# A change to a kernel

A Trainium2 kernel in raw Bass. Each change is traced through the code before it is run; then its result is given, and at the end why.

## The inputs

The reference program's inputs, by name, type and shape:

~~~text
x: float32 [2, 1024, 256]
ctx_1024: float32 [2, 154, 256]
L0_xattn_Wq: float32 [256, 256]
L0_xattn_b_q: float32 [256]
L0_xattn_Wk: float32 [256, 256]
L0_xattn_b_k: float32 [256]
L0_xattn_Wv: float32 [256, 256]
L0_xattn_b_v: float32 [256]
L0_xattn_Wo: float32 [256, 256]
L0_xattn_b_o: float32 [256]
L0_ffn_fast_b: float32 [16, 16]
L0_ffn_w_fc: float32 [1024, 256]
L0_ffn_w_proj: float32 [256, 1024]
L0_ffn_u: float32 [1024, 16]
L0_ffn_v: float32 [16, 256]
L0_ffn_gate: float32 []
L1_xattn_wq_w: float32 [256, 256]
L1_xattn_wk_w: float32 [256, 256]
L1_xattn_wv_w: float32 [256, 256]
L1_xattn_dense_w: float32 [256, 256]
L1_xattn_wq_b: float32 [256]
L1_xattn_wk_b: float32 [256]
L1_xattn_wv_b: float32 [256]
L1_xattn_dense_b: float32 [256]
L1_ffn_w_queries: float32 [256, 256]
L1_ffn_keys: float32 [4, 128, 2, 32]
L1_ffn_down_embed: float32 [4096, 256]
L1_ffn_up_embed: float32 [4096, 256]
L1_ffn_w_gate: float32 [512, 256]
L1_ffn_w_up: float32 [512, 256]
L1_ffn_w_down: float32 [256, 512]
L2_xattn_Wq: float32 [256, 256]
L2_xattn_Wk: float32 [256, 256]
L2_xattn_Wv: float32 [256, 256]
L2_xattn_Wo: float32 [256, 256]
L2_ffn_gate_weight: float32 [8, 256]
L2_ffn_w_gate: float32 [8, 128, 256]
L2_ffn_w_up: float32 [8, 128, 256]
L2_ffn_w_down: float32 [8, 256, 128]
L2_ffn_ws_gate: float32 [256, 256]
L2_ffn_ws_up: float32 [256, 256]
L2_ffn_ws_down: float32 [256, 256]
L3_xattn_Wq: float32 [256, 256]
L3_xattn_bq: float32 [256]
L3_xattn_Wk: float32 [256, 256]
L3_xattn_bk: float32 [256]
L3_xattn_Wv: float32 [256, 256]
L3_xattn_bv: float32 [256]
L3_xattn_Wo: float32 [256, 256]
L3_xattn_bo: float32 [256]
L3_ffn_Wg: float32 [256, 8]
L3_ffn_We: float32 [8, 256, 256]
L3_ffn_be: float32 [8, 256]
~~~

## The kernel

This version passes the check below. Parts that the changes do not touch are left out, as marked.

~~~python
from contextlib import ExitStack
from itertools import groupby
import concourse.bass as bass
import numpy as np
from concourse import mybir
FP, BF, U32 = mybir.dt.float32, mybir.dt.bfloat16, mybir.dt.uint32
ALU, ACT, AX = mybir.AluOpType, mybir.ActivationFunctionType, mybir.AxisListType
P = 128
B, T, D = 2, 1024, 256
S = 154
H, DH = 16, 16
KT = D // P
NCH, CH = 4, 512
TI = CH // P
SR = S - P
SP_ = 160
G4 = 4
EPS = 1e-5
HID0, RANK = 1024, 16
NKEY, TOPK, PH, NEXP1, INTER = 128, 8, 4, 4096, 512
E2, M2 = 8, 10
E3 = 8
U = SP_ // 16
EXT = T + SP_
TOPC = 6
RING, GRP = 20, 4
SLOTS = RING // GRP
NG = PH * TOPK // GRP
UNITS = TI * NG
BANDS, PAR = 4, 2
SWAP = [lane ^ 1 for lane in range(32)]
MAX_UNITS = [(i, g) for i in range(TI) for g in range(2)]
NU = len(MAX_UNITS)
ATTN_PACK = dict(wk=KT * D, wv=KT * D, bk=2, bv=D, wq=KT * D, bq=2, wo=KT * D, bo=D)
CORR_PACK = ATTN_PACK
FFN0_PACK = dict(fc=8 * D, proj=2 * HID0, ut=HID0, v=D, fbt=RANK, gate=1)
FFN1_PACK = dict(wq=KT * D, keys=2 * 512, wg=KT * INTER, wu=KT * INTER, wd=4 * D)
FFN2_PACK = dict(gu=M2 * KT * 2 * P, down=M2 * D, gate=KT * E2)
FFN3_PACK = dict(we=KT * E3 * D, wo=2 * KT * D, gate=KT * E3, be=D)
HALF = P // 2
CONST_PACK = dict(ident=P, mask8=8, padrow=1, parity=PAR, iota8=8, selh=2 * 32, valid=SP_)
LATE_PACK = dict(iota=T, ctxr=KT * B * SP_)
F2_EARLY = 6 * KT * 2 * P
def columns(pack):
    at, out = 0, {}
    for name, n in pack.items():
        out[name] = slice(at, at + n)
        at += n
    return out, at
A_ORDER = ((0, 0), (0, 1), (1, 0), (1, 1), (0, 2), (0, 3), (1, 2), (1, 3), (2, 0), (2, 1), (2, 2), (2, 3))
POS = {chunk: k for k, chunk in enumerate(A_ORDER)}
KV_AFTER = {1: (1, 0), 5: (1, 1), 7: (2, 0), 9: (2, 1)}
RUNS = [[k for k, _ in run] for _, run in groupby(enumerate(A_ORDER), lambda at: at[1][0])]
PIECES = [A_ORDER[run[0]][0] for run in RUNS] + [3]
PIECE_AT = [n for n, run in enumerate(RUNS) for _ in run]
# ... lines 56 to 70 stand in the diff
TERN_STEPS = (4, 8, 2)
def plan():
    todo, shared, fronts, same = {}, [], [], {}
    def add(engine, item, dur, *first, land=0.0):
        dur = DUR[engine].get(item[0], dur) if engine in DUR else dur
        if (engine, item[0]) == ("PE", "y2") and item[2] == 8:
            dur *= 1.8
        first = [f if f[0] in todo else (f, SIGNAL) for f in first if f]
        if item[0] not in ("ld", "in"):
            if (engine, item[0]) in same:
                n = same[engine, item[0]]
                first.append((n, -todo[n][2]))
            same[engine, item[0]] = (engine, item)
        assert all(f in todo for f, _ in first), (item, first)
        todo[engine, item] = (dur, first, land)
        return engine, item
    banks, parts, small = [None], [None], [None, None]
    use = dict(xa=None, xta=None, xtf=None, x1=None)
    for n, t in dict(ctx=9.0, kv=12.0, const=13.0, x0=15.0, q=17.0, x=24.0, f0=33.0, o=36.0, f1=48.0).items():
        add("SP", ("in", n), 0.1, land=t)
    ld = {(n, 0): ("SP", ("in", n)) for n in ("kv", "q", "o")}
    def load(what, n, land, *first):
        ld[what, n] = add("SP", ("ld", what, n), 0.1, *first, land=land)
    def kv(layer, b):
        item = (layer, b)
        shared.append(("kv",) + item)
        old = (layer - 1, 2 * b + 1) if layer else None
        k1 = add("PE", ("kv",) + item, 3.6, ld["kv", layer], ("SP", ("in", "ctx")), ("SP", ("in", "const")), banks[0])
        k2 = add("ACT", ("kv",) + item, 0.9, k1, parts[0])
        k3 = add("DVE", ("kv",) + item, 7.5 if layer == 2 else 5.0, k2, old and ("PE", ("w",) + old + (G4 - 1,)),
                 ld["rope", 0 if b == 0 else 2] if layer == 2 else None)
        banks[0] = parts[0] = k3
        return k3
    def front(tgt, layer, c, *ready):
        item, f = (tgt, layer, c), len(fronts)
        fronts.append(item)
        shared.append(("X",) + item)
        n1 = add("DVE", ("N1",) + item, 2.7, small[f % 2], *ready)
        n2 = add("ACT", ("N2",) + item, 0.8, n1)
        n3 = add("DVE", ("N3",) + item, 1.3, n2)
        if (tgt, layer) == ("f", 1):
            free = ("DVE", ("mu", UNITS * (c - 1) - 1)) if c >= 2 else None
        else:
            free = use["xa"]
        n4 = add("ACT", ("N4",) + item, 2.4, n3, free, use["x1"])
        small[f % 2] = n4
        xt = "xta" if tgt in ("a", "q") or (tgt, c % 2) == ("z", 1) else "xtf"
        x1 = add("PE", ("X",) + item, 1.3, n4, banks[0], ("SP", ("in", "const")), use[xt])
        use["x1"] = x1
        if (tgt, layer) != ("f", 1):
            use["xa"] = x1
        x2 = add("ACT", ("X",) + item, 1.25, x1, use["ix"] if xt == "xtf" and "ix" in use else None)
        banks[0] = x2
        return x2
    def queries(layer, c, xt, k):
        item = (layer, c)
        shared.append(("Q",) + item)
        q1 = add("PE", ("Q",) + item, 3.6, xt, ld["q", PIECE_AT[k]])
        use["xta"] = q1
        old = k >= 2 and ("PE", ("r",) + A_ORDER[k - 2] + (1,))
        if layer < 2:
            banks[0] = add("ACT", ("Q",) + item, 1.3, q1, old)
        else:
            banks[0] = add("DVE", ("Q",) + item, 5.0, q1, old, ld["rope", c])
        return banks[0]
    def attention(layer, c, k, keys_in, queries_in):
        def pe(kind, dur, *at_and_first, n=()):
            return add("PE", (kind, layer, c) + n, dur, *at_and_first)
        def on(engine, kind, *n):
            return engine, (kind, layer, c) + n
        before = A_ORDER[k - 1] if k else None
        for u in range(NU):
            p = pe("p1", 0.8, *((on("DVE", "p1", u - 1),) if u else
                                 (queries_in, keys_in, before and ("DVE", ("y",) + before + (TI - 1,)))), n=(u,))
            top = add("DVE", ("p1", layer, c, u), 1.5, p)
        p = pe("mt", 0.9, top)
        last = add("ACT", ("mt", layer, c), 0.6, p)
        for g in range(2):
            for par in range(PAR):
                p = pe("s", 1.6, last, g and on("ACT", "w", 0), g and on("ACT", "w", 1), n=(g, par))
# ... lines 151 to 163 left out
        if layer < 2:
            bias = add("POOL", ("bo", layer, c), 3.0, (("ACT", ("N4", "a", layer, c)), BIAS_LATER), ld["o", PIECE_AT[k]])
# ... lines 166 to 171 left out
    def ffn0(c, xt, prev):
        for m in range(8):
            p = add("PE", ("h0", c, m), 1.7, xt, *prev, c == 0 and ("ACT", ("tern", 3, 7)), m > 1 and ("ACT", ("h0", c, m - 2)),
                    m and ("PE", ("h0", c, m - 1)))
            sq = add("ACT", ("h0", c, m), 1.3, p)
        use["xtf"] = p
        for i in range(TI):
            p = add("PE", ("y0", c, i), 3.2, sq, i > 1 and ("DVE", ("y0", c, i - 2)), i and ("PE", ("y0", c, i - 1)))
            out = add("DVE", ("y0", c, i), 0.43, p)
        return (out,)
    def ffn1(c, xt, prev):
        p = add("PE", ("q1", c), 3.3, xt, ("SP", ("in", "f1")), *prev)
        done = add("ACT", ("q1", c), 1.25, p)
        for i in range(TI):
            p = add("PE", ("sm1", c, i), 0.8, done)
            top = add("DVE", ("sm1", c, i), 5.3, p)
            p = add("PE", ("gu1", c, i), 3.4, top)
            a = add("ACT", ("gu1", c, i), 0.9, p)
            done = add("DVE", ("gu1", c, i), 0.7, a)
        use["xtf"] = p
        t1 = add("DVE", ("tk1", c), 6.0, top, done)
        a = add("ACT", ("tk1", c), 0.3, t1)
        for n in range(4):
            t2 = add("DVE", ("ix1", c, n), (4.4, 3.6, 3.6, 1.9)[n], a, c >= 2 and ("DVE", ("ga", UNITS * (c - 1) - 1)))
        use["ix"] = t2
        for i in range(TI):
            p = add("PE", ("y1", c, i), 1.7, done, i > 1 and ("DVE", ("y1", c, i - 2)), i and ("PE", ("y1", c, i - 1)))
            out = add("DVE", ("y1", c, i), 0.43, p)
        for g in range(UNITS * c, UNITS * (c + 1)):
            first, back, last = g % NG == 0, g - SLOTS, g % NG == NG - 1
            f = add("POOL", ("gf", g), 4.0, t2, back >= 0 and ("POOL", ("ad", back)), back >= 0 and ("DVE", ("ad", back)),
                    land=LAND)
            m = add("DVE", ("mu", g), 1.3, f, g and ("DVE", ("mu", g - 1)))
            a = add("ACT", ("th", g), 2.5, m, g >= 4 and ("DVE", ("ew", g - 4)))
            e = add("DVE", ("ew", g), 0.45, a, g >= 4 and ("ACT", ("sc", g - 4)))
            s = add("ACT", ("sc", g), 0.5, e)
            add("DVE", ("ad", g), 1.65, e, out, g and ("DVE", ("ad", g - 1)))
            p = add("POOL", ("ad", g), 0.8, s, g and ("POOL", ("ad", g - 1)), first and g and ("DVE", ("ga", g - 1)))
            if last:
                add("DVE", ("ga", g), 0.45, p, ("DVE", ("ad", g)))
        return out, t2
    def ffn2(c, xt, prev):
        p = add("PE", ("lg2", c), 1.3, xt, ld["f2a", 0], *prev)
        s = add("ACT", ("lg2", c), 0.6, p)
        route = add("DVE", ("lg2", c), 5.5, s)
        free, done, behind = s, [], 2 if c == LAST else 1
        def down(r, *first):
# ... lines 219 to 223 left out
            p = add("PE", ("y2", c, e), 3.4 if e == 8 else 1.8, done[r + 1], *first)
            out = add("DVE", ("y2", c, e), 2.0, p, route)
# ... lines 226 to 228 left out
        for q, m in enumerate(GUS):
            p = add("PE", ("gu2", c, m), 3.4, free, m >= 6 and ld["f2b", 0], (p, 0.0))
            s = add("ACT", ("gu2", c, m), 0.62, p)
            done.append(add("DVE", ("gu2", c, m), 0.7, s, c == LAST and q >= 7 and ("PE", ("y2", c, OUTS[max(q - 8, 0)]))))
# ... lines 233 to 238 left out
        use["xtf"] = ("PE", ("gu2", c, 7))
        return (out,)
    ring_free = ("DVE", ("ga", UNITS * NCH - 1))
    def kv3():
        shared.append(("K3",))
        p = add("PE", ("K3",), 5.2, ld["kv", 3], banks[0])
        k = banks[0] = add("ACT", ("K3",), 1.6, p, ring_free)
        shared.append(("V3",))
        p = add("PE", ("V3",), 5.2, ld["late", 0], banks[0])
        v = banks[0] = add("ACT", ("V3",), 1.4, p, ring_free)
        stored = add("SP", ("vw",), 0.4, v, land=2.2)
        return k, add("SP", ("vr",), 1.6, (stored, 0.0), land=4.0)
    def queries3(c, space):
        xt = front("q", 3, c, x_ready[3, c])
        shared.append(("Q3", c))
        p = add("PE", ("q3", c), 3.7, xt, ld["q", len(PIECES) - 1], banks[0])
        use["xta"] = p
        banks[0] = add("ACT", ("q3", c), 1.6, p, space)
        return banks[0]
    kv_in = {(0, 0): kv(0, 0)}
    xt = front("a", 0, 0, ("SP", ("in", "x0")))
    q_in = queries(0, 0, xt, 0)
    kv_in[0, 1] = kv(0, 1)
    load("kv", 1, 5.0, ("DVE", ("kv", 0, 1)))
# ... lines 263 to 276 left out
    for k, (layer, c) in enumerate(A_ORDER):
        a_out = attention(layer, c, k, kv_in[layer, c // 2], q_in)
        if k in KV_AFTER:
            kl, kb = KV_AFTER[k]
            kv_in[kl, kb] = kv(kl, kb)
            if kb:
                load("kv", kl + 1, 5.0, kv_in[kl, kb])
# ... lines 284 to 286 left out
        if k + 1 < len(A_ORDER):
# ... lines 288 to 293 left out
            if nl == 2 and n_c < NCH - 1:
                load("rope", n_c + 1, 6.0, ("DVE", ("Q", 2, n_c)))
# ... lines 296 to 302 left out
        x_ready[layer + 1, c] = ("DVE", ("ga", UNITS * (c + 1) - 1)) if layer == 1 else prev[0]
# ... lines 304 to 306 left out
        if (layer, c) == (1, NCH - 1):
            load("f2b", 0, 18.0, prev[0])
            load("late", 0, 15.0, ("DVE", ("ga", UNITS * NCH - 1)))
# ... lines 310 to 312 left out
    def correlate(b, keys, queries_in, values):
        for g in range(2):
            p = add("PE", ("co", b, g), 8.7, keys, banks_free, *queries_in)
            a = add("ACT", ("co", b, g), 1.1, p, attn_free, b and ("SP", ("rr", b - 1)))
            stored = add("SP", ("cw", b, g), 0.4, a, land=2.5)
        turned = add("SP", ("cr", b), 0.2, (stored, 0.0), values, land=3.5)
        p = add("PE", ("tp", b), 1.6, turned, a)
        t = add("DVE", ("tp", b), 4.0, p)
        a = add("ACT", ("tp", b), 0.3, t)
# ... lines 322 to 325 left out
    def rolled(b, rolls, values):
        for g in range(2):
            p = add("PE", ("o3", b, g), 8.7, rolls, values)
            a = add("ACT", ("o3", b, g), 1.2, p, ("DVE", ("vs3", 1)), b and ("PE", ("y3", b - 1, TI - 1)))
        bias = add("POOL", ("bo3", b), 6.0, ("ACT", ("N4", "q", 3, 2 * b + 1)), ld["o", len(PIECES) - 1])
        for i in range(TI):
            p = add("PE", ("y3", b, i), 2.4, a, ld["f3", 0], i > 1 and ("DVE", ("y3", b, i - 2)))
            out = add("DVE", ("y3", b, i), 0.95, p, bias)
        return out
    def ffn3(c, xt, prev):
        p = add("PE", ("lg3", c), 1.3, xt, ld["f3", 0], *prev)
        t = add("DVE", ("l3", c), 1.2, p, c and ("DVE", ("lg3", c - 1)))
        a = add("ACT", ("lg3", c), 0.5, t)
        gates = add("DVE", ("lg3", c), 7.0, a, c > 1 and ("DVE", ("u3", c - 2, 4 * TI - 1)))
        n, out = Z_BANKS[c // 2], []
        for y in range(4 * TI):
            p = add("PE", ("u3", c, y), 1.95, (p, 0.0), y >= n and out[y - n], c < 2 and y == 1 and t)
            out.append(add("DVE", ("u3", c, y), 1.1, p, gates))
        use["xta" if c % 2 else "xtf"] = p
        return gates, out[-1]
    def bias3(c, gates):
        shared.append(("Z3", c))
        g = add("PE", ("gt3", c), 0.6, gates, banks[0])
        a = add("ACT", ("gt3", c), 0.7, g)
        g = add("PE", ("be3", c), 1.4, a)
        banks[0] = add("DVE", ("be3", c), 2.0, g, c and ("DVE", ("u3", c - 1, 4 * TI - 1)))
        return banks[0]
    keys = [add("DVE", ("ks3", b), 3.0, keys0, attn_free if b else ring_free) for b in range(B)]
    values = [add("DVE", ("vs3", 0), 3.0, values_in)]
    rolls = correlate(0, keys[0], queries_in[:2], values[0])
    values.append(add("DVE", ("vs3", 1), 3.0, values_in, ("PE", ("co", 0, 1))))
# ... lines 357 to 367 left out
    rank, after = {}, {n: [] for n in todo}
# ... lines 369 to 374 left out
    order = {e: [] for e in ("PE", "ACT", "DVE", "POOL", "SP")}
# ... lines 376 to 390 left out
def build(nc, io):
# ... lines 392 to 398 left out
    with ctx:
# ... lines 400 to 432 left out
        dots, thalf, ew = (sb(s, [P, 4, GRP]) for s in ("dots", "thalf", "ew"))
# ... lines 434 to 457 left out
        for name, n in dict(keysm=PAR * 2 * B * SP_, keyr=2 * B * 2 * 32, va=4 * 512, queries=2 * 2 * CH, qsw=CH, kts=2 * SP_,
                            ksw=2 * SP_, m4=TI * P, mt=CH // 2, sel=8 * P // 2, selr=2 * 64 // 2, prest=2 * CH).items():
# ... lines 460 to 470 left out
        mt = places["mt"].bitcast(BF)
# ... lines 472 to 475 left out
        def vrest(b):
            at = VA_AT + 1024 + b * 512
            return bufB[:, at:at + 512].rearrange("p (g n) -> p g n", g=G4)
# ... lines 479 to 488 left out
        fr_var, fr_std, fr_sc, fr_xn, fr_tp, fr_ev = (
            sem(s) for s in ("fr_var", "fr_std", "fr_sc", "fr_xn", "fr_tp", "fr_ev"))
        kv_k, kv_kt, kv_v, kv_vc, kv_z, kv_p = (sem(s) for s in ("kv_k", "kv_kt", "kv_v", "kv_vc", "kv_z", "kv_p"))
# ... lines 492 to 538 left out
        class Own:
            def __init__(self, eng, s):
                self.eng, self.s, self.n = eng, s, 0
            def mark(self, ins):
                self.n += 1
                ins.then_inc(self.s, 1)
            def wait(self):
                self.eng.wait_ge(self.s, self.n)
            def link(self, ins):
                self.mark(ins)
                self.wait()
# ... lines 550 to 565 left out
        q1 = bf(0, 1024).rearrange("p (g n) -> p g n", g=2)
# ... lines 567 to 604 left out
        be3 = rest3[:, 1024 + KT * E3:1024 + KT * E3 + D]
# ... lines 606 to 633 left out
        def _(eng):
            mm = eng.matmul
            def shared_banks(item):
                before = user_before(item, ("kv", "X", "Q", "Y2", "K3", "V3", "Q3", "Z3"))
# ... lines 638 to 642 left out
                if before[0] == "K3":
                    eng.wait_ge(k3_kt, 2 * B)
                    return
                if before[0] == "V3":
# ... lines 647 to 654 left out
                if before[0] == "X":
                    eng.wait_ge(fr_ev, KT * (front_of[before[1:]] + 1))
                elif before[0] == "kv":
# ... lines 658 to 662 left out
            def transposes(tgt, layer, c):
                f = front_of[tgt, layer, c]
                eng.wait_ge(ld_const, 16)
                shared_banks(("X", tgt, layer, c))
# ... lines 667 to 672 left out
            def project(layer, c):
                shared_banks(("Q", layer, c))
# ... lines 675 to 680 left out
            def kv(layer, b):
# ... lines 682 to 684 left out
                shared_banks(("kv", layer, b))
# ... lines 686 to 719 left out
            def score(layer, c, g, par):
# ... lines 721 to 732 left out
                for z in range(BANDS):
                    ins = mm(bank(z), sel[band(z), 2 * g + par, :], mt[band(z), :], start=False, stop=True)
                ins.then_inc(at_s2, 1)
            def score_rest(layer, c, g):
# ... lines 737 to 743 left out
                for side in range(2):
                    for z in range(2):
                        r = band(2 * side + z)
                        ins = mm(psum[half(z), side, :], selr[r, g, :], mt[r, :], start=False, stop=True, skip_group_check=True)
                ins.then_inc(at_s2, 1)
            def weigh(layer, c, G):
# ... lines 750 to 754 left out
                mm(bank(at), vrest(b)[:, G, :], prest[:, G % 2, :], start=True, stop=False, skip_group_check=True)
# ... lines 756 to 839 left out
            def similar1(c, i):
# ... lines 841 to 844 left out
                for p in range(2):
                    for z in range(2):
                        r = slice(64 * z, 64 * z + 64)
                        ins = mm(psum[:, 6 + z, 256 * p:256 * (p + 1)], q1[r, p, i * P:(i + 1) * P],
# ... lines 849 to 899 left out
            def keys3():
                eng.wait_ge(ld_kv, 16 * 4)
                shared_banks(("K3",))
# ... lines 903 to 907 left out
            def values3():
                eng.wait_ge(ld_late, 16)
                shared_banks(("V3",))
# ... lines 911 to 917 left out
            def q3(c):
# ... lines 919 to 988 left out
            def bias3(c):
                eng.wait_ge(f3_gs, c + 1)
                for t in range(TI):
                    ins = mm(psum[:, 4 + t // 2, (t % 2) * D:(t % 2 + 1) * D], gatet[0:E3, t * P:(t + 1) * P], be3[0:E3, :],
# ... lines 993 to 1010 left out
            work = {"X": transposes, "Q": project, "kv": kv, "p1": first_pass, "mt": turn_max, "s": score, "r": score_rest,
                    "w": weigh, "t": turn_back, "o": turn_out, "y": project_out, "tern": tern, "low": low, "h0": hidden0, "y0": out0,
                    "q1": queries1, "sm1": similar1, "gu1": gate1, "y1": out1, "lg2": logits2, "gu2": gate2_up2, "y2": out2,
                    "K3": keys3, "V3": values3, "q3": q3, "co": corr, "tp": top, "o3": out3, "y3": project3, "lg3": logits3,
                    "gt3": turn_gates3, "be3": bias3, "u3": experts3}
# ... lines 1016 to 1019 left out
        def _(eng):
            act = eng.activation
            own = Own(eng, own_act)
            def gathered_sums(g):
# ... lines 1024 to 1027 left out
                for j in range(GRP):
                    row = ring[:, at + j, 0:D]
                    own.mark(act(row, row, ACT.Identity, accum_out=dots[:, g % 4, j:j + 1]))
                own.wait()
                act(thalf[:, g % 4, :], dots[:, g % 4, :], ACT.Tanh, scale=0.5).then_inc(f1_th, 1)
            def weighted_rows(g):
                at = GRP * (g % SLOTS)
                eng.wait_ge(f1_ew, g + 1)
                for j in (3,):
                    row = ring[:, at + j, D:2 * D]
                    ins = act(row, row, ACT.Copy, scale=ew[:, g % 4, j:j + 1])
# ... lines 1039 to 1074 left out
            def kv(layer, b):
# ... lines 1076 to 1081 left out
            def turn_max(layer, c):
# ... lines 1083 to 1086 left out
                act(mt[:, :], bank(0), ACT.Copy).then_inc(at_mts, 1)
# ... lines 1088 to 1125 left out
            def queries1(c):
                for p in range(2):
                    eng.wait_ge(f1_q, 2 * c + p + 1)
                    act(q1[:, p, :], bank(6 + p), ACT.Copy).then_inc(f1_qt, 1)
# ... lines 1130 to 1154 left out
            def q3(c):
# ... lines 1156 to 1189 left out
            work = {"th": gathered_sums, "sc": weighted_rows, "N2": deviation, "N4": norm, "X": transposes, "Q": project,
                    "kv": kv, "mt": turn_max, "s": score, "r": score_rest, "w": weigh, "o": turn_out, "tern": tern, "h0": hidden0, "q1": queries1, "gu1": gate1, "tk1": top1,
                    "lg2": logits2, "gu2": gate2_up2, "K3": keys3, "V3": values3, "q3": q3, "co": corr, "tp": top, "o3": out3,
                    "lg3": logits3, "gt3": turn_gates3}
# ... lines 1194 to 1197 left out
        def _(eng):
# ... lines 1199 to 1207 left out
            def weights_of(g):
# ... lines 1209 to 1212 left out
                own.link(stt(ew[:, s, :], dots[:, s, :], 0.5, prob[c % 2][:, at:at + GRP], ALU.mult, ALU.mult))
                stt(ew[:, s, :], thalf[:, s, :], 1.0, ew[:, s, :], ALU.add, ALU.mult).then_inc(f1_ew, 1)
            def add_rows(g):
# ... lines 1216 to 1221 left out
                own.link(stt(x, ring[:, at, D:2 * D], ew[:, g % 4, 0:1], x, ALU.mult, ALU.add))
                own.link(stt(x, ring[:, at + 1, D:2 * D], ew[:, g % 4, 1:2], x, ALU.mult, ALU.add))
                stt(x, ring[:, at + 2, D:2 * D], ew[:, g % 4, 2:3], x, ALU.mult, ALU.add).then_inc(f1_acc, 1)
# ... lines 1225 to 1229 left out
            def variance(tgt, layer, c):
# ... lines 1231 to 1246 left out
                for i in range(TI):
                    own.mark(eng.bn_stats(stats[:, i, :], x_sb[:, c * TI + i, :]))
                own.wait()
                for i in range(TI):
                    own.mark(eng.bn_aggr(mv[:, z, i, :], stats[:, i, :]))
                own.wait()
# ... lines 1253 to 1264 left out
            def project(layer, c):
                k = chunk(layer, c)
                if layer == 2:
# ... lines 1268 to 1271 left out
                    for g in range(2):
                        own.mark(stt(q[:, g, :], bank(4 + g), 0.25, cos, ALU.mult, ALU.mult))
# ... lines 1274 to 1279 left out
            def selectors():
                eng.wait_ge(ld_const, 16)
                own.link(eng.tensor_reduce(rows8[:, :], ident.rearrange("p (z r) -> p r z", z=BANDS)[:, 0:8, :], AX.X, ALU.add))
# ... lines 1283 to 1285 left out
            def kv(layer, b):
# ... lines 1287 to 1291 left out
                if layer == 2:
# ... lines 1293 to 1295 left out
                    own.mark(tt(kts[:, :, 0:S], kts[:, :, 0:S], cos, ALU.mult))
                    own.mark(tt(ksw[:, :, 0:S], ksw[:, :, 0:S], sin, ALU.mult))
                    own.wait()
# ... lines 1299 to 1306 left out
                eng.wait_ge(kv_z, 1)
# ... lines 1308 to 1310 left out
                tt(vmain(b).rearrange("p (h n) -> p h n", h=H)[:, :, 0:DH], psum[:, 5, 0:D].rearrange("p (h d) -> p h d", h=H),
                   bias.rearrange("p (h d) -> p h d", h=H), ALU.add)
                for z in range(4):
                    r = slice(32 * z, 32 * z + SR)
                    ins = tt(vrest(b)[r, :, z * 32:z * 32 + DH],
# ... lines 1316 to 1318 left out
            def first_pass(layer, c, u):
# ... lines 1320 to 1323 left out
                eng.reduce_max(m4[:, i, :].rearrange("p (z r) -> p z r", z=BANDS)[:, :, PAR * g:PAR * g + PAR],
                               psum[:, 0:BANDS, 0:PAR * S].rearrange("p z (a s) -> p z a s", a=PAR), AX.X).then_inc(at_mx, 1)
            def turn_back(layer, c, G):
# ... lines 1327 to 1329 left out
                own.link(eng.reciprocal(oden[:, G], sums_and_values[:, :, :, DH]))
                tt(onorm[:, :, G * 4 * DH:(G + 1) * 4 * DH].rearrange("p i (j d) -> p i j d", j=4), sums_and_values[:, :, :, 0:DH],
                   cast(oden[:, G].unsqueeze(3), [P, TI, 4, DH]), ALU.mult).then_inc(at_on, 1)
# ... lines 1333 to 1338 left out
            def scales(n):
# ... lines 1340 to 1342 left out
                own.link(eng.tensor_reduce(absum[:, rows], src, AX.X, ALU.add, apply_absolute_value=True))
                own.link(ts(sclip[:, rows], absum[:, rows], 1.0 / (D if n < 2 else HID0), 1e-5, ALU.mult, ALU.max))
                own.mark(ts(hi_th[:, rows], sclip[:, rows], 0.5, None, ALU.mult))
                own.link(ts(lo_th[:, rows], sclip[:, rows], -0.5, None, ALU.mult))
            def ternary(rows):
                for r in rows:
                    nat, n_ = (fcnat[:, r, :], D) if r < 8 else (projnat[:, r - 8, :], HID0)
                    own.mark(ts(tplus[:, 0:n_], nat, hi_th[:, r:r + 1], sclip[:, r:r + 1], ALU.is_gt, ALU.mult))
                    own.link(ts(tminus[:, 0:n_], nat, lo_th[:, r:r + 1], sclip[:, r:r + 1], ALU.is_lt, ALU.mult))
                    own.link(tt(nat, tplus[:, 0:n_], tminus[:, 0:n_], ALU.subtract))
            def tern(r, n):
# ... lines 1354 to 1359 left out
                if r == 2:
                    ternary((8 + n,))
                    if n == 1:
                        eng.sem_inc(tn_proj, 1)
# ... lines 1364 to 1369 left out
            def similar1(c, i):
# ... lines 1371 to 1374 left out
                for p in range(2):
                    for h in range(PH):
                        own.mark(eng.max(topv[:, p, i * PH + h, :], sims(p, h)))
                own.wait()
# ... lines 1379 to 1385 left out
            def top1(c):
                eng.wait_ge(f1_tk, 4 * c + 4)
                eng.wait_ge(f1_hm, 4 * c + 4)
                own.mark(eng.tensor_copy(topf, topi))
                n = 16
                own.link(tt(sums, cast(topv[:, 0].unsqueeze(3), [P, n, 8, 8]), cast(topv[:, 1].unsqueeze(2), [P, n, 8, 8]), ALU.add))
                for r in range(n):
                    own.mark(eng.max(best[:, r, :], sums[:, r].rearrange("p i j -> p (i j)")))
                own.wait()
                ex = ex1.rearrange("p (r k) -> p r k", r=n)
                tt(ex, best, cast(best[:, :, 0:1], [P, n, 8]), ALU.subtract).then_inc(f1_sc, 1)
            def rows1(c, part):
                n = 16
                ex = ex1.rearrange("p (r k) -> p r k", r=n)
                own.wait()
                if part == 0:
                    for r in range(n):
                        own.mark(eng.max_index(pos[:, r * 8:r * 8 + 8], best[:, r, :], sums[:, r].rearrange("p i j -> p (i j)")))
                    own.wait()
                    own.mark(ts(pside[0], pos, 3, None, ALU.logical_shift_right))
                    own.link(ts(pside[1], pos, 7, None, ALU.bitwise_and))
                    for z in range(2):
                        own.mark(eng.tensor_copy(psidef[z], pside[z]))
                if part in (1, 2):
# ... lines 1410 to 1413 left out
                    own.mark(eng.reduce_sum(pick[z], eq.rearrange("p r k j -> p (r k) j"), AX.X))
                if part == 3:
# ... lines 1416 to 1420 left out
                    own.link(eng.reduce_sum(esum, ex, AX.X))
# ... lines 1422 to 1426 left out
            def best_two(src, tv, ti, tf):
                for i in range(TI):
                    own.mark(eng.max(tv[:, i, :], src[:, i * 8:(i + 1) * 8]))
                own.wait()
                for i in range(TI):
                    own.mark(eng.max_index(ti[:, i, :], tv[:, i, :], src[:, i * 8:(i + 1) * 8]))
                own.wait()
                own.link(eng.tensor_copy(tf, ti))
            def spread(comb, tv, tf, scale):
                shape = [P, TI, 8]
                for r in range(2):
                    own.mark(tt(comb[r], cast(tf[:, :, r:r + 1], shape), cast(iota8.unsqueeze(1), shape), ALU.is_equal))
                own.wait()
                for r in range(2):
                    own.mark(tt(comb[r], comb[r], cast(tv[:, :, r:r + 1], shape), ALU.mult))
                own.wait()
# ... lines 1443 to 1468 left out
            def keys3(b):
# ... lines 1470 to 1472 left out
                else:
                    for g in range(2):
                        for z in range(B):
                            own.mark(eng.memset(k3t[:, g, z * SP_ + S:(z + 1) * SP_], 0.0))
                    own.wait()
# ... lines 1478 to 1494 left out
            def top(b):
# ... lines 1496 to 1499 left out
                own.mark(eng.max_index(topj[r, :], topm[r, :], cor[r, :]))
                tt(topw[r, :], topm[r, :], cast(topm[r, 0:1], [H, 8]), ALU.subtract).then_inc(tp_n, 1)
            def rolls(b, n):
# ... lines 1503 to 1509 left out
                if n == TOPC - 1:
                    eng.sem_inc(tp_r, 1)
            def weights3(b, r):
                eng.wait_ge(tp_n, b + 1)
                own.wait()
                own.link(eng.tensor_copy(topjf[r, :], topj[r, :]))
                own.link(ts(topjf[r, :], topjf[r, :], -1.0, float(T), ALU.mult, ALU.add))
                own.link(ts(topm[r, :], topjf[r, :], float(T), float(T), ALU.is_ge, ALU.mult))
                own.link(tt(topjf[r, :], topjf[r, :], topm[r, :], ALU.subtract))
                eng.wait_ge(tp_e, b + 1)
                own.link(eng.reduce_sum(rsum3[r, 0:1], topw[r, 0:TOPC], AX.X))
                own.link(eng.reciprocal(rsum3[r, 1:2], rsum3[r, 0:1]))
                own.link(ts(topw[r, :], topw[r, :], rsum3[r, 1:2], None, ALU.mult))
            def project3(b, i):
                eng.wait_ge(o3_bo, b + 1)
                eng.wait_ge(o3_y, TI * b + i + 1)
                own.mark(add_x(2 * b, i, psum[:, 2 * (i % 2), 0:D]))
                own.wait()
                add_x(2 * b, TI + i, psum[:, 2 * (i % 2) + 1, 0:D]).then_inc(o3_x, 1)
            def shifted3(c):
                eng.wait_ge(f3_lg, c + 1)
                lg = psum[:, 6, 0:TI * E3].rearrange("p (i e) -> p i e", i=TI)
                own.link(eng.reduce_max(mx3, lg, AX.X))
                tt(ex3.rearrange("p (i e) -> p i e", i=TI), lg, cast(mx3.unsqueeze(2), [P, TI, E3]), ALU.subtract).then_inc(f3_ls, 1)
            def gates3(c):
                shape = [P, TI, E3]
                ex = ex3.rearrange("p (i e) -> p i e", i=TI)
                if c >= 2:
                    eng.wait_ge(f3_gp, c - 1)
                eng.wait_ge(f3_ex, c + 1)
                own.link(eng.reduce_sum(s3[0], ex, AX.X))
                own.link(eng.reciprocal(s3[1], s3[0]))
                own.link(tt(pr3.rearrange("p (i e) -> p i e", i=TI), ex, cast(s3[1].unsqueeze(2), shape), ALU.mult))
                best_two(pr3, tv3, ti3, tf3)
                own.link(tt(s3[2], tv3[:, :, 0], tv3[:, :, 1], ALU.add))
                own.link(eng.reciprocal(s3[3], s3[2]))
                spread(comb3[c % 2], tv3, tf3, s3[3])
                eng.sem_inc(f3_gt, 1)
            added3 = [0]
            def bias3(c):
                eng.wait_ge(f3_b, c + 1)
                if added3[0]:
                    eng.wait_ge(f3_x, added3[0])
                for t in range(TI):
                    ins = add_x(c, t, psum[:, 4 + t // 2, (t % 2) * D:(t % 2 + 1) * D])
                    if t < TI - 1:
                        own.mark(ins)
                own.wait()
                ins.then_inc(f3_bx, 1)
                eng.wait_ge(f3_bx, c + 1)
            def experts3(c, y):
                i, K = y // 4, TI * 4 * c + y
                eng.wait_ge(f3_y, K + 1)
                if K:
                    eng.wait_ge(f3_x, K)
                own.wait()
                for r in range(2):
                    e = 2 * (y % 4) + r
                    ins = stt(x_sb[:, c * TI + i, :], psum[:, unit_bank3(c, y), r * D:(r + 1) * D], comb3[c % 2][0][:, i, e:e + 1],
                              x_sb[:, c * TI + i, :], ALU.mult, ALU.add)
                    if r == 0:
                        own.link(ins)
                ins.then_inc(f3_x, 1)
                added3[0] = K + 1
            work = {"mu": multiply, "ew": weights_of, "ad": add_rows, "ga": add_half, "N1": variance, "N3": factors,
                    "Q": project, "kv": kv, "p1": first_pass, "t": turn_back, "y": project_out, "tern": tern, "low": low,
                    "y0": out0, "sm1": similar1, "gu1": gate1, "tk1": top1, "ix1": rows1, "y1": out1,
                    "lg2": logits2, "gu2": gate2_up2, "y2": out2, "ks3": keys3, "vs3": values3, "tp": top, "tq": rolls,
                    "y3": project3, "l3": shifted3, "lg3": gates3, "be3": bias3, "u3": experts3}
            for item in order["DVE"]:
                if item[0] in work:
                    work[item[0]](*item[1:])
        @block.gpsimd
        def _(eng):
            own = Own(eng, own_pool)
            for b in range(B):
                own.mark(eng.memset(vmain(b).rearrange("p (h n) -> p h n", h=H)[:, :, DH:32], 1.0))
                own.mark(eng.memset(vrest(b), 0.0))
            own.mark(eng.memset(m4, 0.0))
            own.wait()
# ... lines 1590 to 1597 stand in the diff
                    eng.wait_ge(f1_idx, 2 * (c + 1))
                if g >= SLOTS:
                    eng.wait_ge(f1_acc, g - SLOTS + 1)
                for j in range(GRP):
                    if g >= SLOTS and j == GRP - 1:
                        eng.wait_ge(f1_half, g - SLOTS + 1)
                    eng.indirect_dma_start(ring[:, s * GRP + j, :], None, io["table"],
                                           bass.IndirectOffsetOnAxis(ap=rowid[c % 2][:, at + j:at + j + 1], axis=0))\
                        .then_inc(gathered[s], 16)
            def add_rows(g):
                at = GRP * (g % SLOTS)
                up = ring[:, at + 3, D:2 * D]
                eng.wait_ge(f1_wt, g + 1)
                if g % NG == 0:
                    if g:
                        eng.wait_ge(f1_tile, g // NG)
                    eng.tensor_copy(half_sum[:, :], up).then_inc(f1_half, 1)
                else:
                    eng.wait_ge(f1_half, g)
                    eng.tensor_tensor(half_sum[:, :], half_sum[:, :], up, ALU.add).then_inc(f1_half, 1)
            def add_bias(layer, c):
                eng.wait_ge(ld_o, 16 * (PIECE_AT[chunk(layer, c)] + 1))
                eng.wait_ge(fr_xn, TI * (front_of["a", layer, c] + 1))
                for i in range(TI):
                    ins = eng.tensor_tensor(x_sb[:, c * TI + i, :], x_sb[:, c * TI + i, :], wattn[:, AC["bo"]], ALU.add)
                ins.then_inc(at_bo, 1)
            def add_bias3(b):
                eng.wait_ge(ld_o, 16 * len(PIECES))
                eng.wait_ge(fr_xn, TI * (front_of["q", 3, 2 * b + 1] + 1))
                for t in range(8 * b, 8 * b + 8):
                    ins = eng.tensor_tensor(x_sb[:, t, :], x_sb[:, t, :], wattn[:, AC["bo"]], ALU.add)
                ins.then_inc(o3_bo, 1)
            work = {"gf": fetch, "ad": add_rows, "bo": add_bias, "bo3": add_bias3}
            for item in order["POOL"]:
                work[item[0]](*item[1:])
            eng.drain().then_inc(end_pool, 1)
        @block.sync
        def _(eng):
            loads = {}
            def load(dst, src, s):
                loads[s.name] = (s, loads.get(s.name, (s, 0))[1] + 16)
                eng.dma_start(dst, src).then_inc(s, 16)
            def weights(layer, names, s):
                cols = slice(AC[names[0]].start, AC[names[-1]].stop)
                load(wattn[:, cols], io[f"attn{layer}"][:, cols], s)
            x_in = io["x"].rearrange("(i p) d -> p i d", p=P)
            load(ctxt[:, :, :].rearrange("p k n -> p (k n)"), io["ctxt"], ld_ctx)
            load(ctx4[:, :], io["ctx4"], ld_ctx)
            weights(0, ("wk", "bv"), ld_kv)
            load(const[:, :], io["const"], ld_const)
            load(x_sb[:, 0:TI, :], x_in[:, 0:TI, :], ld_x0)
            weights(0, ("wq", "bq"), ld_q)
            load(x_sb[:, TI:, :], x_in[:, TI:, :], ld_x)
            load(raw0, io["ffn0"], ld_f0)
            weights(0, ("wo", "bo"), ld_o)
            load(wf[:, 4096:4096 + F1N], io["ffn1"], ld_f1)
            load(gate2[:, :], io["ffn2"][:, F2["gate"]], ld_f2a)
            def refill(what, n):
                if what == "kv":
                    eng.wait_ge(kv_v, B * n)
                    eng.wait_ge(kv_vc, B * n)
                    weights(n, ("wk", "bv"), ld_kv)
                if what == "q":
                    k = RUNS[n - 1][-1]
                    eng.wait_ge(sk_p, k + 1)
                    weights(PIECES[n], ("wq", "bq"), ld_q)
                if what == "o":
                    eng.wait_ge(at_wo, TI * (RUNS[n - 1][-1] + 1))
                    if PIECES[n - 1] < 2:
                        eng.wait_ge(at_bo, RUNS[n - 1][-1] + 1)
                    weights(PIECES[n], ("wo", "bo") if PIECES[n] < 3 else ("bo", "bo"), ld_o)
                if what == "rope":
                    if n == 0:
                        eng.wait_ge(f0_x, TI * NCH)
                    else:
                        eng.wait_ge(sk_p, chunk(2, n - 1) + 1)
                        eng.wait_ge(kv_p, 2 * B + (1 if n < 3 else 2))
                    load(rope, io["rope"][:, :, (n % 2) * CH:(n % 2 + 1) * CH], ld_rope)
                if what == "f2a":
                    eng.wait_ge(f0_x, TI * NCH)
# ... lines 1678 to 1693 left out
            def turn_values3():
                ring_left(eng)
                eng.wait_ge(k3_wr, 16 * 4)
                for b in range(B):
                    for g in range(2):
                        src = scrv[b].rearrange("(u s) (a h d) -> a h s u d", s=16, a=2, d=DH)[g]
# ... lines 1700 to 1753 left out
def constants():
    p = np.arange(P)
    selh = np.zeros((P, 2, 32), np.float32)
    for a in range(2):
        selh[p, a, 8 * a + p // 16] = 1.0 / DH
    mask8 = (p[:, None] // 16 == np.arange(8)[None]).astype(np.float32)
    padrow = np.where(p % 32 < SR, 0.0, -3e38).astype(np.float32)[:, None]
    parity = (p[:, None] // DH % 2 == np.arange(2)[None]).astype(np.float32)
# ... lines 1762 to 1766 left out
    inv = (np.float32(10000.0) ** (-np.arange(0, DH, 2, dtype=np.float32) / np.float32(DH))).astype(np.float32)
    ang = (np.arange(T, dtype=np.float32)[None, :] * inv[:, None]).astype(np.float32)
    d = p % DH
# ... lines 1770 to 1772 left out
def kernel(**inputs):
# ... lines 1774 to 1777 left out
    def attention(wq, wk, wv, wo, bq, bk, bv, bo):
        return packed(ATTN_PACK, wq=by_rows(wq), wk=by_rows(wk), wv=by_rows(wv), wo=by_rows(wo), bq=per_feature(bq),
                      bk=per_feature(bk), bv=on_all(bv), bo=on_all(bo))
    l0, l1, l2, l3 = ({k[9:]: v for k, v in a.items() if k.startswith(f"L{i}_xattn")} for i in range(4))
# ... lines 1782 to 1786 left out
    rest[..., :SR] = ctx[:, P:].transpose(0, 2, 1)[:, :, None]
# ... lines 1788 to 1796 left out
    arrays["attn3"] = packed(CORR_PACK, wq=by_rows(l3["Wq"]), wk=by_rows(l3["Wk"]), wv=by_rows(l3["Wv"]), wo=by_rows(l3["Wo"]),
                            bq=per_feature(l3["bq"]), bk=per_feature(l3["bk"]), bv=on_all(l3["bv"]), bo=on_all(l3["bo"]))
# ... lines 1799 to 1811 left out
    wo = l3["Wo"].reshape(4, HALF, D).transpose(1, 0, 2)
# ... lines 1813 to 1815 left out
    ins, io = {}, {}
# ... lines 1817 to 1823 left out
~~~

## The check

Each version is built for the chip and then run in the instruction-level simulator with its race detector on. The run must end, and the outputs must be finite and agree with the reference within bounds. A version can fail by a data race, a semaphore race, a deadlock, NaN or inf, wrong values, a read of memory that it has not written, or a refusal by the build. The simulator fills memory that was never written with NaN and refuses most reads of bytes that still belong to an earlier tile.

## Change 1, to the kernel above

~~~diff
--- before.py
+++ after.py
@@ -56,15 +56,15 @@
 GUS = (8, 9, 0, 1, 2, 3, 4, 5, 6, 7)
 OUTS = (8, 0, 1, 2, 3, 4, 5, 6, 7)
 DUR = dict(
-    PE=dict(kv=4.0, X=1.3, Q=3.7, p1=0.85, mt=0.8, s=1.6, r=1.45, w=2.3, t=0.52, o=0.7, y=1.0, h0=1.9, y0=3.6, q1=4.0, sm1=1.3,
-            gu1=4.2, y1=2.1, lg2=2.5, gu2=3.8, y2=2.4, K3=5.2, V3=5.2, q3=3.7, co=8.7, tp=1.6, o3=8.7, y3=2.4, lg3=1.3, gt3=0.6,
-            be3=1.4, u3=1.95),
-    ACT=dict(kv=0.9, N2=1.2, N4=2.1, X=1.2, Q=1.4, mt=0.65, s=2.3, r=1.5, w=0.65, o=0.65, h0=1.3, q1=1.25, gu1=1.3, tk1=1.2,
-             th=2.7, sc=0.55, lg2=1.4, gu2=1.0, K3=1.6, V3=1.4, q3=1.6, co=1.1, tp=0.3, o3=1.2, lg3=0.5, gt3=0.7),
-    DVE=dict(kv=3.2, N1=2.6, N3=1.0, p1=1.45, t=0.7, y=0.45, h0=0.78, y0=0.45, sm1=4.3, gu1=0.72, tk1=5.2, mu=1.27,
-             ew=0.45, ad=1.7, ga=0.45, Q=6.2, lg2=5.5, gu2=0.72, y2=1.95, ks3=3.0, vs3=3.0, tp=4.0, y3=0.95, l3=1.2, lg3=7.0,
-             be3=2.0, u3=1.1),
-    POOL=dict(bo=3.7, gf=5.0, ad=0.8, bo3=6.0))
+    PE=dict(kv=3.9, X=1.45, Q=4.1, p1=1.0, mt=0.7, s=1.6, r=1.5, w=2.4, t=0.5, o=0.75, y=1.1, h0=2.0, y0=3.7, q1=4.6, sm1=1.25,
+            gu1=4.9, y1=2.1, lg2=2.6, gu2=3.95, y2=2.4, K3=3.9, V3=6.4, q3=3.7, co=8.8, tp=3.0, o3=9.5, y3=2.0, lg3=2.2, gt3=0.6,
+            be3=1.9, u3=1.9),
+    ACT=dict(kv=0.9, N2=1.2, N4=2.05, X=1.1, Q=1.35, mt=0.6, s=2.4, r=1.4, w=0.6, o=0.6, h0=1.2, q1=1.15, gu1=1.45, tk1=1.0,
+             th=2.05, sc=0.5, lg2=1.4, gu2=1.1, K3=1.3, V3=1.2, q3=1.55, co=1.0, tp=0.5, o3=1.1, lg3=0.6, gt3=0.6),
+    DVE=dict(kv=3.1, N1=2.05, N3=0.97, p1=1.45, t=0.64, y=0.43, h0=0.7, y0=0.43, sm1=3.9, gu1=0.69, tk1=3.9, mu=1.25,
+             ew=0.41, ad=1.6, ga=0.42, Q=5.6, lg2=5.0, gu2=0.69, y2=1.5, ks3=2.95, vs3=2.9, tp=3.8, y3=0.85, l3=1.0, lg3=6.5,
+             be3=1.9, u3=0.98),
+    POOL=dict(bo=3.2, gf=5.1, ad=0.8, bo3=5.6))
 SIGNAL, LAND, BIAS_LATER = 0.22, 4.0, 10.0
 Z_BANKS = (2, 4)
 LAST = NCH - 1
@@ -1590,8 +1590,9 @@
             eng.sem_inc(at_mz, 1)
             for b in range(B):
                 for j in range(4):
-                    ins = eng.memset(vrest(b)[32 * j:32 * j + SR, :, j * 32 + DH:j * 32 + 32], 1.0)
-            ins.then_inc(kv_z, 1)
+                    own.mark(eng.memset(vrest(b)[32 * j:32 * j + SR, :, j * 32 + DH:j * 32 + 32], 1.0))
+            own.wait()
+            eng.sem_inc(kv_z, 1)
             def fetch(g):
                 c, s, at = g // UNITS, g % SLOTS, g % UNITS * GRP
                 if at == 0:
~~~

### Trace

**Step 1. The hunks.**
Hunk 1 replaces the numbers in `DUR` for PE, ACT, DVE and POOL. `plan()` reads them in `add`. The table touches no buffer, bank or semaphore directly; it can alter the lists `order[...]` that each engine's program follows.
Hunk 2 is in the Pool block. The eight memsets of `vrest(b)` ones now each pass through `own.mark` (semaphore `own_pool`), followed by `own.wait()` and `eng.sem_inc(kv_z, 1)`. Before, only the last memset incremented `kv_z`. Addresses, shapes and values are unchanged.

**Step 2. Does every key still resolve?**
`DUR[engine].get(item[0], dur)` falls back to the given duration, so a missing key could not raise. Compared name by name, the PE row still has kv, X, Q through u3. ACT has kv through gt3, DVE has kv through u3 with `l3` and `lg3`, and POOL has bo, gf, ad, bo3. No key is lost or invented. All values are positive, and the 1.8 factor for `y2` with `item[2] == 8` still applies.

**Step 3. The Pool prologue by hand.**
With B = 2, the first loop marks two memsets per b, giving `n` = 4; `m4` makes 5. `own.wait()` waits for `own_pool >= 5`, then `at_mz` becomes 1.
Then b = 0, j = 0 writes partitions 0 to 25, columns 16 to 31, and `n` = 6. j = 1 writes partitions 32 to 57, `n` = 7. A middle trip, b = 1, j = 0, gives `n` = 10, and the last, b = 1, j = 3, writes partitions 96 to 121, `n` = 13. The second wait is `own_pool >= 13`.
Can different increments meet the wait at 5? The later eight are issued only after that wait has passed, so exactly five exist. At 13, all thirteen are required and no later mark has been issued. In the printed Pool functions `own` is not used again.

**Step 4. Is `sem_inc` a sound signal here?**
The Trainium skill's PSUM page warns that an increment on a sequencer instruction does not show that earlier engine instructions have completed. Here `own.wait()` stands directly in front, and each memset carries its own completion increment by `ins.then_inc(self.s, 1)`. So `kv_z` rises only after all eight memsets have finished.
The consumer is `eng.wait_ge(kv_z, 1)` in the DVE `kv`. One increment is made, as before. The DVE then writes `vrest(b)[r, :, z * 32:z * 32 + DH]`, columns 0 to 15 of each block, while the ones go to 16 to 31. The zero memset covered both and was waited for at 5, so its order is closed too.
Could this deadlock? The Pool prologue waits on its own memsets alone, which depend on no other engine. It closes without a cycle.

**Step 5. What keeps the order legal when durations move?**
Apart from the `ld` and `in` items, two instructions of one kind on one engine keep their order: `if (engine, item[0]) in same` adds the predecessor as a dependency. Counted waits such as `fr_ev, KT * (front_of[...] + 1)` or `fr_xn` therefore still count the same items.
The `shared` list is appended in the fixed order of the Python calls, not by time, and `banks[0]` chains its users. `user_before` therefore sees the same sequence under both tables. The list-scheduling code itself is left out (lines 367 to 390); it is not guessed at.

**Step 6. Is a code wait missing from the plan, so that a new order could deadlock?**
Pool `fetch` waits `f1_idx >= 2 * (c + 1)`; the plan has `t2`. It waits `f1_acc >= g - SLOTS + 1` and, for j = 3, `f1_half` with the same count. The plan has both `("DVE", ("ad", back))` and `("POOL", ("ad", back))`. At g = 5, back = 0 and both counts are 1, matching.
Pool `add_rows` at the first unit of a tile waits `f1_tile >= g // NG`; with NG = 8 and g = 8 that is 1, and the plan has `("DVE", ("ga", 7))`.
`refill("rope", 3)` waits `kv_p >= 6`, which is kv (2, 1). The plan names Q (2, 2). Kv (2, 1) is made after k = 9 and precedes Q (2, 2) in the `banks[0]` chain, so it comes earlier. For n = 1 the count 5 is kv (2, 0), created after k = 7 and ahead of Q (2, 0) on the same chain.
None of the waits checked in this step turns out to need an item the plan lets fall later.

**Step 7. Layer 3 additions into `x_sb`.**
`bias3` and `experts3` can interleave differently. `bias3` waits `f3_x >= added3[0]`, where `added3` is set while the code walks the real order, and ends with `wait_ge(f3_bx, c + 1)`. For K = 0 `experts3` waits nothing on `f3_x`, but any earlier bias has been waited for. For K = 17 it waits 17. The last, K = 63, waits 63. The order adapts to any interleaving.
`comb3[c % 2]` at c = 2 depends on `("DVE", ("u3", 0, 15))` in the plan, so its overwrite cannot be placed ahead of that item.

**Step 8. Four-slot `ew` and `dots`.**
Can `ew(4)` be placed before the DVE `ad(0)`, which reads `ew[:, 0, ...]`? The plan gives `ew(g)` the dependency `("ACT", ("sc", g - 4))`, not `("DVE", ("ad", g - 4))`. Five ring slots would admit g = 4, and `ad(0)` also needs `out` of `y1`. So the plan does not exclude it by an edge.
By times, `gf` is now 5.1 per unit, so `gf(4)` starts some 20 us after `gf(0)` starts, and `ew(4)` comes later still. `y1` needs about 4 x 2.1 = 8.4 us of PE after `done`. It can run while `tk1` (3.9) and `ix1` (13.5 in total) run, before `gf(0)`. `tk1` falls from 5.2 to 3.9, a small shift against that margin. Later, `gf(g + 1)` needs `ad(g - 4)`, which keeps pressure on `ad`. The order is likely safe, though it rests on timing. Lines in `weights_of` and the scheduler are left out, so this remains a residual risk.

**Step 9. Split DVE phases.**
`tk1` and the `ix1` parts may have other items between them. `rows1` opens with `own.wait()`, which covers the marks of `best`, `topf`, `psidef` and `pick`. The exponent input is signalled by `f1_sc`. The marks count on one DVE object, so intervening marks only raise the value waited for. This holds for any order.

**Step 10. Weighing.**
Hunk 2 adds a mark on each of the eight memsets and is closed by `own.wait()` at 13. Hunk 1 only reorders, within dependencies and fixed chains. The riskiest access is the `ew[:, g % 4]` reuse; for the first g = 4 it is kept apart by the gather time, and afterwards pressed by `gf`'s dependency on `("DVE", ("ad", back))`. No certain fault was found. The forecast is that the version passes, with the unseen reordering as the main doubt.

Verdict before the run: it passes the check (chance of passing: 80 in 100).

### Result

The version passed the check. It also gave the right result on a Trainium2 chip.

## Why change 1 passed

A near version failed with a data race:

~~~text
RaceCondition: Serialization hazard (Pool instruction with Q7 core 0 writing SBUF partitions 32-47 then Pool instruction with Q7 core 2 writing SBUF partitions 32-47): the earlier instruction is Pool instruction #15 and engine Pool is only synchronized with Pool instructions through #9 when the current instruction issues; two Q7 cores both reading, or both writing, the same 16 SBUF partitions at the same time can corrupt data and hang the Pool engine (seen on trn2 hardware). Make the Pool engine wait for the earlier instruction's completion before it issues the current one.
Earlier instruction:
[cut]
~~~

From that version to this one:

~~~diff
--- before.py
+++ after.py
@@ -1591,6 +1591,7 @@
             for b in range(B):
                 for j in range(4):
-                    ins = eng.memset(vrest(b)[32 * j:32 * j + SR, :, j * 32 + DH:j * 32 + 32], 1.0)
-            ins.then_inc(kv_z, 1)
+                    own.mark(eng.memset(vrest(b)[32 * j:32 * j + SR, :, j * 32 + DH:j * 32 + 32], 1.0))
+            own.wait()
+            eng.sem_inc(kv_z, 1)
             def fetch(g):
                 c, s, at = g // UNITS, g % SLOTS, g % UNITS * GRP
~~~

The place most easily broken is the order between the eight ones-memsets and the first later Pool instruction that starts at partition 0. Slices such as `vrest(b)[32 * j:32 * j + SR, ...]` start at 32 for j = 1, so, counted from the start partition, Q7 core 0 writes partitions 32-47. An instruction starting at 0 has core 2 write them. `own.wait()` at `own_pool` 13 makes Pool wait for all eight before it goes on.

In the near version only the last memset signalled, to `kv_z`, and Pool itself did not wait. Its message names core 0, then core 2, on partitions 32-47. Likely that is a j = 1 memset, then a full-height addition in `add_bias`; the second instruction's name is cut. The rule, that Pool must wait for the earlier completion, comes from the message. The Trainium skill's GPSIMD reference also says that consecutive Pool instructions are no barrier between cores.

The eight memsets cannot clash with each other: each j keeps its own partitions, and both values of b give them the same cores. The starting kernel had the old form and passed. Likely its order from the old `DUR` put the DVE wait on `kv_z` ahead of what released the first addition through `fr_xn`. That order is not printed.

The trace in hindsight. The forecast was right. The deciding facts are in steps 3 and 4, which recount correctly: 5 + 8 = 13 marks, all waited for. They treat the wait as protection for `kv_z` and the DVE `kv` that waits on it and then writes `vrest(b)`, however. The Pool-to-Pool hazard between cores was never raised, and step 10 named the `ew` reuse as riskiest instead.



Steps 5, 6 and 8 leaned on left-out scheduling, and step 8 also on estimated times. The passing run settles the `ew[:, g % 4]` doubt and the deadlock doubt for the order actually built. The chip result is also right for that order.

To carry over. When a duration table reorders a statically scheduled kernel, check each pair of Pool compute instructions with different start partitions that touch the same 16-partition block, and find the wait by which Pool sees the first complete. A signal that only another engine waits for may protect the pair in one order and not in the next.
